# Two context attentions, a gated expert FFN and a routed expert stage

A Trainium2 kernel in raw Bass, and a series of changes to it. Each change is traced through the code, then its result is given.

The kernel keeps 16 batches of 128 rows in SBUF and runs its stages one after another, separated by `engines_meet`. Within an attention stage the compute engines together unroll a software pipeline over batches, with several batches in flight at different offsets of `b`. The tensor engine writes scores, transposes and projections into eight PSUM banks. The scalar and vector engines read those banks into SBUF, often into slots chosen by a batch index modulo 2 to 5, and the pool engine builds masked operands and normalises probabilities in SBUF. Hand-overs between compute engines inside an attention stage use named semaphores that rise by one per completed step, and `wait_ge` or `after` holds an engine until the count that fills or frees a slot or bank.

## The inputs

The reference program's inputs, by name, type and shape:

~~~text
x: float32 [16, 128, 128]
ctx_768: float32 [16, 128, 96]
L0_xattn_wq: float32 [128, 128]
L0_xattn_bq: float32 [128]
L0_xattn_wk: float32 [96, 128]
L0_xattn_bk: float32 [128]
L0_xattn_wv: float32 [96, 128]
L0_xattn_bv: float32 [128]
L0_xattn_wo: float32 [128, 128]
L0_xattn_bo: float32 [128]
L0_ffn_gate_w: float32 [8, 128]
L0_ffn_We: float32 [8, 128, 128]
L1_xattn_Wq: float32 [128, 1024]
L1_xattn_Wk: float32 [96, 1024]
L1_xattn_Wv: float32 [96, 1024]
L1_xattn_Wo: float32 [1024, 128]
L1_xattn_bo: float32 [128]
L1_xattn_q_down: float32 [128, 32]
L1_xattn_q_up: float32 [32, 1024]
L1_xattn_q_alpha: float32 [1]
L1_xattn_k_down: float32 [96, 32]
L1_xattn_k_up: float32 [32, 1024]
L1_xattn_k_alpha: float32 [1]
L1_xattn_v_down: float32 [96, 32]
L1_xattn_v_up: float32 [32, 1024]
L1_xattn_v_alpha: float32 [1]
L1_xattn_o_down: float32 [1024, 32]
L1_xattn_o_up: float32 [32, 128]
L1_xattn_o_alpha: float32 [1]
L1_xattn_Wk_ipa: float32 [96, 1024]
L1_xattn_Wv_ipa: float32 [96, 1024]
L1_ffn_router_w1: float32 [128, 128]
L1_ffn_router_w2: float32 [128, 16]
L1_ffn_w1: float32 [16, 128, 256]
L1_ffn_w2: float32 [16, 128, 256]
L1_ffn_w3: float32 [16, 256, 128]
~~~

## The kernel

This version passes the check below. Parts that the changes do not touch are left out, as marked.

~~~python
from contextlib import ExitStack
import concourse.bass as bass
from concourse import mybir
F32 = mybir.dt.float32
BF16 = mybir.dt.bfloat16
I32 = mybir.dt.int32
ALU = mybir.AluOpType
ACT = mybir.ActivationFunctionType
X = mybir.AxisListType.X
B, S, D = 16, 128, 128
C = 96
H = 16
D0 = D // H
D1 = 64
ID = H * D1
RANK = 32
IPA = 4
ORG = S - IPA
E0 = 8
E1, F1 = 16, 256
EG = E1 // 4
CAP = 32
EPS = 1e-5
CH = 4
NCH = H // CH
BANK = 512
def named(make, prefix, names):
    return type(prefix, (), {name: make(f"{prefix}_{name}") for name in names.split()})
def after(eng, sem, value):
    if not isinstance(value, int) or value >= 1:
        eng.wait_ge(sem, value)
def there(b):
    return not isinstance(b, int) or 0 <= b < B
def there_expert(e):
    return not isinstance(e, int) or e < E1
# ... lines 36 to 45 left out
def build_program(nc, T, out):
    with ExitStack() as ctx:
        def sb(name, shape, dt=F32):
            return ctx.enter_context(nc.sbuf_tensor(name, shape, dt))
        def sem(name):
            return ctx.enter_context(nc.semaphore(name))
        banks = ctx.enter_context(nc.psum_tensor("bank", [128, 8, BANK], F32))
# ... lines 53 to 55 left out
        MAXB = bank[0]
        SCB = bank[1:3]
        OB = bank[3:5]
        PB = bank[5:7]
        TB = bank[7]
        def tile_rows(i):
            return slice(32 * i, 32 * i + 32)
        def blocks(b_, rows=128):
            return b_[0:rows, :].rearrange("p (g n) -> p g n", g=CH)
# ... lines 65 to 77 left out
            def again(self):
                self.at = 0
            def take(self, shape, dt=F32):
                rows, dims = shape[0], shape[1:]
                n = 1
                for d in dims:
                    n *= d
                words = n if dt in (F32, I32) else n // 2
                assert self.at + words <= self.size, (self.at + words, self.size)
                flat = self.tile[0:rows, self.at:self.at + words]
                self.at += words
                if dt != F32:
                    flat = flat.bitcast(dt)
                letters = "abcde"[:len(dims)]
                return flat.rearrange(f"p ({' '.join(letters)}) -> p {' '.join(letters)}",
                                      **dict(zip(letters, dims)))
# ... lines 94 to 104 left out
        p0T = early.take([128, 2, CH, CH, 128])
        vm0 = early.take([128, 5, CH, 128])
        km0 = early.take([128, 3, CH, 128], BF16)
        early.take([128, 1024])
        attn0_slots = early.at
        k0T = sb("k0T", [128, 4, 128])
        q0T = sb("q0T", [128, 2, 128])
        q0_bf = sb("q0_bf", [128, 3, 128], BF16)
        xn_in = sb("xn_in", [128, 3, D])
        negmax0 = sb("negmax0", [128, 2, 128], BF16)
        negmax0T = sb("negmax0T", [128, 2, 128], BF16)
        rsum0 = sb("rsum0", [128, 2, 128])
        o0T = sb("o0T", [128, 2, 128])
# ... lines 118 to 214 left out
        ipa_v_dram = nc.dram_tensor("ipa_v_scratch", (B, 2 * IPA, 8, D), F32, kind="Internal").ap()
        block = ctx.enter_context(nc.Block())
        made = named(sem, "made", "ext consts ident hmask masks cols bias_w bias_p bias ones")
        got = named(sem, "got", "x0 x ctx0 ctx attn0 ffn0 attn1 ipa route stored")
        ln = named(sem, "ln", "stats mv veps rstd")
        phase_end = sem("phase_end")
        A = named(sem, "a", "ctx_tr cT xn xb tr xT qkv q_sb q_bf k_sb vm km qm smax maxed negT negT_sb "
                            "score exp pv rsum o proj x_new stats")
        F = named(sem, "f", "gate_tr gateT lower xn tr xT logit step ex slot y ys0 ys1 ysum x_new stats")
        W = named(sem, "w", "turned downT alpha zeros made taken out back")
        Z = named(sem, "z", "xn tr xT q q_sb k0 k1 k0_sb k1_sb v v_sb score maxed sub exp sum rsum norm turned p_sb o o_sb "
                            "proj x_new stats ipa_score ipa_step ipa_sub ipa_exp ipa_p ipa_turn ipa_pT")
        R = named(sem, "r", "wide count xn tr xT hid h logit step ex turned slot")
        G = named(sem, "g", "xn row turned oh got xg")
        X1 = named(sem, "x", "w0 w1 w2 w3 gv silu h eo eo_act eo_dve")
        w_in = (X1.w0, X1.w1, X1.w2, X1.w3)
        Y = named(sem, "y", "sum x_new stored")
        turn_bank = [bank[n] for n in (0, 3, 4, 7)]
        def down_rows(n):
            return slice(0, RANK) if n == 0 else slice(C, C + RANK)
        FOLDS = 16
        def fold_bank(s):
            return OB[s] if s < 2 else bank[(6, 7, 0, 5)[(s - 2) % 4]]
        def engines_meet(eng, n):
            eng.drain().then_inc(phase_end, 1)
            eng.wait_ge(phase_end, 5 * n)
        def dve_xn(dve, Z, b, u):
            dve.tensor_scalar(xn[:, u, :], x_all[:, b, :], mv[:, b, 0:1], rstd[:, b, :],
                              ALU.subtract, ALU.mult).then_inc(Z.xn, 1)
        def dve_residual(dve, Z, t, add):
            dve.tensor_tensor(x_all[:, t, :], add, x_all[:, t, :], ALU.add).then_inc(Z.x_new, 1)
            dve.wait_ge(Z.x_new, t + 1)
        def dve_stats(dve, Z, t):
            dve.bn_stats(stats[:, t, :], x_all[:, t, :]).then_inc(Z.stats, 1)
# ... lines 249 to 323 left out
        def _(pool):
# ... lines 325 to 332 left out
            for base, way in ((0, 1), (D0 - 1, -1)):
                pool.wait_ge(made.hmask, 1 if way == 1 else 2)
                pool.affine_select(out=hmask[:, :], in_=hmask[:, :], compare_op=ALU.is_ge, fill=0.0, base=base,
                                   pattern=[[-D0 * way, H]], channel_multiplier=way).then_inc(made.hmask, 1)
            pool.tensor_copy(ext[:, :, :], ident[:, 0:C].unsqueeze(1).broadcast_to((128, 2, C))).then_inc(made.ext, 1)
            def rstds(n, first, end):
                pool.wait_ge(ln.veps, 2 * n - 1 if first == 0 else 2 * n)
                pool.tensor_tensor(rstd[:, first:end, 0], veps[:, first:end], minus_half[:, first:end], ALU.pow)\
                    .then_inc(ln.rstd, 1)
            for g in range(CH):
                cols = own_col[:, g, :].rearrange("p (i c) -> p i c", i=4)
                pool.memset(cols, 0.0).then_inc(made.cols, 1)
                pool.wait_ge(made.cols, 2 * g + 1)
                pool.memset(cols[:, :, D0 * g:D0 * g + D0], 1.0).then_inc(made.cols, 1)
            rstds(1, 0, 4)
            pool.memset(negmax0[:, :, :], 0.0).then_inc(made.consts, 1)
            wide0 = (128, CH, 128)
            own_rows = own_row[:, :].unsqueeze(2).broadcast_to(wide0)
            pool.wait_ge(made.masks, 1)
            pool.wait_ge(made.bias, 1)
            def body(b):
                a, c = b + 4, b + 3
                if b == -3:
                    rstds(1, 4, B)
                if there(a):
                    pool.wait_ge(A.xn, a + 1)
                    pool.tensor_tensor(x_all[:, a, :], x_all[:, a, :], bias0[:, :], ALU.add).then_inc(A.xb, 1)
                if there(c):
                    pool.wait_ge(A.k_sb, c + 1)
                    after(pool, A.smax, 2 * (c - 2))
                    pool.tensor_tensor(km0[:, c % 3, :, :], k0T[:, c % 4, :].unsqueeze(1).broadcast_to(wide0), own_rows,
                                       ALU.mult).then_inc(A.km, 1)
                    pool.wait_ge(A.q_sb, c + 1)
                    after(pool, A.score, 2 * (c - 3))
                    pool.tensor_tensor(qm0[:, c % 4, :, :], q0T[:, c % 2, :].unsqueeze(1).broadcast_to(wide0), own_rows,
                                       ALU.mult).then_inc(A.qm, 1)
            for b in range(-4, B):
                body(b)
            rstds(2, 0, B - 2)
            rstds(2, B - 2, B)
            engines_meet(pool, 1)
            pool.memset(ipa_kT, 0.0).then_inc(W.zeros, 1)
            pool.memset(ipa_vT, 0.0).then_inc(W.zeros, 1)
# ... lines 376 to 384 left out
            for b in range(B):
                for n in range(CH):
                    pool.wait_ge(Z.rsum, CH * b + n + 1)
                    part = p1[:, b % 2, n, :, :]
                    pool.tensor_tensor(part, part, rsum1[:, b % 2, CH * n:CH * n + CH].unsqueeze(2).broadcast_to((128, CH, ORG)),
                                       ALU.mult).then_inc(Z.norm, 1)
            pool.memset(rw2_wide[:, :], 0.0).then_inc(R.wide, 1)
            pool.iota(count_i[:, :], [[1, 128]], base=0, channel_multiplier=0).then_inc(R.count, 1)
# ... lines 393 to 401 left out
            def body(b, u):
                pool.wait_ge(R.tr, 4)
                after(pool, G.got, b - 1)
                pool.tensor_copy(xn[:, u, :], xn_all[:, b, :]).then_inc(G.xn, 1)
# ... lines 406 to 413 left out
        def _(dve):
# ... lines 415 to 421 left out
            def first_statistics(first, end, loaded):
                dve.wait_ge(loaded, 16)
                for b in range(first, end):
                    dve_stats(dve, ln, b)
                variances(ln.stats, 1, first, end)
# ... lines 427 to 433 left out
            dve.wait_ge(made.masks, 2)
            dve.tensor_copy(pick0[:, :, :], first_row[:, :].unsqueeze(2).broadcast_to((128, CH, 128))).then_inc(made.masks, 1)
            def xn0_of(b):
                dve.tensor_scalar(xn_in[:, b % 3, :], x_all[:, b, :], mv[:, b, 0:1], rstd[:, b, :],
                                  ALU.subtract, ALU.mult).then_inc(A.xn, 1)
            dve.wait_ge(ln.rstd, 1)
            xn0_of(0)
            dve.wait_ge(got.attn0, 16 * 8)
            dve.tensor_copy(bv0_wide[:, :], bv0[:, :].broadcast_to((128, 128))).then_inc(made.bias_w, 1)
            dve.wait_ge(made.bias_p, 1)
            dve.tensor_tensor(bias0[:, :], OUT0[:, 0:D], bias0[:, :], ALU.add).then_inc(made.bias, 1)
            dve.wait_ge(made.consts, 2)
            dve.wait_ge(made.cols, 2 * CH)
            def normalize(to, first, end, rstds_done, done):
                dve.wait_ge(ln.rstd, rstds_done)
                for b in range(first, end):
                    dve.tensor_scalar(to[:, b, :], x_all[:, b, :], mv[:, b, 0:1], rstd[:, b, :],
                                      ALU.subtract, ALU.mult).then_inc(done, 1)
            def maxima(m, pair):
                dve.wait_ge(A.smax, 2 * m + pair + 1)
                after(dve, A.negT, m - 1)
                to = negmax0[:, m % 2, :].rearrange("p (i r) -> p i r", i=4)[:, 2 * pair:2 * pair + 2, 0:CH]
                dve.tensor_reduce(to, MAX0.rearrange("p i (g n) -> p i g n", g=CH), X, ALU.max, negate=True)\
                    .then_inc(A.maxed, 1)
            def body(b):
                c, n, m, t, y = b + 3, b + 1, b + 2, b - 1, b - 2
                if b == -3:
                    first_statistics(4, B, got.x)
                if there(y):
                    dve.wait_ge(A.proj, y + 1)
                if there(n):
                    dve.wait_ge(A.negT, n + 1)
                    dve.tensor_copy(negmax0T[:, n % 2, :], OUT0[:, 256:384]).then_inc(A.negT_sb, 1)
                if there(y):
                    dve.wait_ge(A.xb, y + 1)
                    dve_residual(dve, A, y, OUT0[:, 384:512])
                if there(m):
                    maxima(m, 0)
                if there(y):
                    dve_stats(dve, A, y)
                if there(c):
                    dve.wait_ge(A.qkv, c + 1)
                    dve.wait_ge(A.q_bf, c + 1)
                    if there(b + 4):
                        dve.wait_ge(A.xT, b + 5)
                    dve.tensor_tensor(vm0[:, c % 5, :, :], TURN0[:, 384:512].unsqueeze(1).broadcast_to((128, CH, 128)),
                                      own_col[:, :, :], ALU.mult).then_inc(A.vm, 1)
                if b == -3:
                    dve.wait_ge(ln.rstd, 2)
                if there(b + 5):
                    xn0_of(b + 5)
                if there(m):
                    maxima(m, 1)
                if there(t):
                    dve.wait_ge(A.pv, t + 1)
                    dve.reciprocal(rsum0[:, t % 2, :], OUT0[:, 128:256]).then_inc(A.rsum, 1)
                    dve.wait_ge(A.rsum, t + 1)
                    dve.tensor_tensor(o0T[:, t % 2, :], OUT0[:, 0:128], rsum0[:, t % 2, :], ALU.mult).then_inc(A.o, 1)
            for b in range(-4, B + 2):
                if b == B:
# ... lines 494 to 502 left out
            steps = 0
            def step(ins):
                nonlocal steps
                steps += 1
                ins.then_inc(F.step, 1)
                dve.wait_ge(F.step, steps)
            each, pairs = (128, B, E0), (128, B, E0, E0)
# ... lines 510 to 526 left out
            def body(b, u):
                t, half = b - 1, E0 // 2
                if there(b):
                    dve.wait_ge(F.y, b + 1)
                    dve.tensor_tensor(ys[:, u, half:E0, :], blocks((SCB, OB)[u][1]),
                                      ffn_w[:, b, half:E0].unsqueeze(2).broadcast_to((128, half, D)), ALU.mult)\
                        .then_inc(F.ys1, 1)
                if there(t):
                    dve.wait_ge(F.ysum, t + 1)
                    dve_residual(dve, F, t, ysum[:, 1 - u, :])
                if there(b):
                    dve.wait_ge(F.ys1, b + 1)
                    dve.wait_ge(F.ys0, 4 * b + 4)
                    dve.tensor_reduce(ysum[:, u, :], ys[:, u, :, :].rearrange("p e d -> p d e"), X, ALU.add)\
                        .then_inc(F.ysum, 1)
                if there(t):
                    dve_stats(dve, F, t)
# ... lines 544 to 553 left out
            engines_meet(dve, 2)
            dve.wait_ge(ln.rstd, 6)
            def xn1_of(b):
                dve_xn(dve, Z, b, b % 2)
            def shifted(b, n):
                got_s = bank[n][:, 0:CH * ORG].rearrange("p (c n) -> p c n", c=CH)
                dve.wait_ge(Z.score, CH * b + n + 1)
                dve.tensor_reduce(negmax1[:, b % 2, CH * n:CH * n + CH], got_s, X, ALU.max, negate=True).then_inc(Z.maxed, 1)
            def turned(t, n):
                dve.wait_ge(Z.turned, CH * t + n + 1)
                dve.tensor_copy(p1T[:, CH * n:CH * n + CH, :], blocks(bank[(4, 6, 5, 4)[n]], ORG)).then_inc(Z.p_sb, 1)
            def summed(b, n):
                dve.wait_ge(Z.exp, CH * b + n + 1)
                part = slice(CH * n, CH * n + CH)
                dve.tensor_reduce(sums1[:, b % 2, part], p1[:, b % 2, n, :, :], X, ALU.add).then_inc(Z.sum, 1)
                dve.wait_ge(Z.sum, CH * b + n + 1)
                dve.reciprocal(rsum1[:, b % 2, part], sums1[:, b % 2, part]).then_inc(Z.rsum, 1)
            def ipa_scores(f):
                dve.wait_ge(Z.ipa_score, f + 1)
                sc = bank[7][:, 0:H * IPA].rearrange("p (h j) -> p h j", h=H)
                dve.tensor_reduce(ipa_max[:, f % 2, :], sc, X, ALU.max).then_inc(Z.ipa_step, 1)
                dve.wait_ge(Z.ipa_step, f * 3 + 1)
                dve.tensor_tensor(ipa_s[:, f % 2, :, :], sc, ipa_max[:, f % 2, :].unsqueeze(2).broadcast_to((128, H, IPA)),
                                  ALU.subtract).then_inc(Z.ipa_sub, 1)
            def ipa_norm(f):
                dve.wait_ge(Z.ipa_exp, f + 1)
                dve.tensor_reduce(ipa_sum[:, f % 2, :], ipa_s[:, f % 2, :, :], X, ALU.add).then_inc(Z.ipa_step, 1)
                dve.wait_ge(Z.ipa_step, f * 3 + 2)
                dve.reciprocal(ipa_sum[:, f % 2, :], ipa_sum[:, f % 2, :]).then_inc(Z.ipa_step, 1)
                dve.wait_ge(Z.ipa_step, f * 3 + 3)
                dve.tensor_tensor(ipa_s[:, f % 2, :, :], ipa_s[:, f % 2, :, :],
                                  ipa_sum[:, f % 2, :].unsqueeze(2).broadcast_to((128, H, IPA)), ALU.mult)\
                    .then_inc(Z.ipa_p, 1)
            def body(b):
                f, t = b + 1, b - 1
                if there(b):
                    shifted(b, 0)
                if there(t):
                    turned(t, 0)
                if there(f):
                    ipa_scores(f)
                if there(b):
                    shifted(b, 1)
                if there(t):
                    turned(t, 1)
                if there(b):
                    summed(b, 0)
                    shifted(b, 2)
                if there(t):
                    turned(t, 2)
                if there(f):
                    ipa_norm(f)
                if there(b):
                    shifted(b, 3)
                if there(f):
                    dve.wait_ge(Z.k0, f + 1)
                    dve.tensor_copy(k1T[:, f % 2, 0:4, :], bank[6][:, 0:4 * ORG].rearrange("p (c n) -> p c n", c=4))\
                        .then_inc(Z.k0_sb, 1)
                if there(t):
                    turned(t, 3)
                if there(b):
                    summed(b, 1)
                    summed(b, 2)
                if there(f):
                    dve.wait_ge(Z.ipa_turn, f + 1)
                    dve.tensor_copy(ipa_pT[0:H * IPA, f % 3, :], bank[7][0:H * IPA, 0:128]).then_inc(Z.ipa_pT, 1)
                if there(b):
                    summed(b, 3)
                if there(t):
                    dve.wait_ge(Z.proj, t + 1)
                    dve_residual(dve, Z, t, bank[7][:, 0:D])
                    dve_stats(dve, Z, t)
                if there(b + 3):
                    xn1_of(b + 3)
# ... lines 628 to 690 left out
            def body(b, u):
                after(dve, G.turned, b - 1)
                for g in range(EG):
                    ins = dve.tensor_scalar(oh_bf[:, u, g, :], count[:, :], slot_at[:, b, g:g + 1], None, ALU.is_equal)
                ins.then_inc(G.row, 1)
# ... lines 696 to 706 left out
            def body(e, g, q):
                if there_expert(e + 1):
                    gated(e + 1, g, q + 1)
                for k in range(EG):
                    dve.tensor_scalar(ohw[:, e, k, :], count[:, :], slot_at[:, e, k:k + 1],
                                      slot_w[:, e, k:k + 1], ALU.is_equal, ALU.mult)
                dve.wait_ge(X1.eo, e + 1)
                for n in range(4):
                    ins = dve.tensor_copy(eo_rows(g, q, 1, n), eo_got(q, 1, n))
                ins.then_inc(X1.eo_dve, 1)
# ... lines 717 to 719 left out
            with dve.Fori(0, B // 2) as i:
                for u in range(2):
                    b = i * 2 + u
                    dve.wait_ge(Y.sum, b + 1)
                    dve.tensor_tensor(x_all[:, b, :], bank[u][:, 0:D], x_all[:, b, :], ALU.add).then_inc(Y.x_new, 1)
        @block.scalar
        def _(act):
            act.preload_act_table(ACT.Exp)
            act.wait_ge(got.attn0, 16 * 8)
            def body(b):
                a, c, n = b + 4, b + 3, b + 4
                if n < 4:
                    act.wait_ge(A.ctx_tr, n + 1)
                    act.activation(cT_all[:, 4 * n:4 * n + 4, :], blocks(SC0[:, n, :], C), ACT.Copy).then_inc(A.cT, 1)
                if there(c):
                    act.wait_ge(A.qkv, c + 1)
                if there(a):
                    act.wait_ge(A.tr, a + 1)
                    act.activation(xT[:, a % 2, :], TURN0[:, 0:128], ACT.Copy).then_inc(A.xT, 1)
                if there(c):
                    act.activation(k0T[:, c % 4, :], TURN0[:, 256:384], ACT.Identity, bias=bk0[:, :]).then_inc(A.k_sb, 1)
                    after(act, A.qm, c - 1)
                    act.activation(q0T[:, c % 2, :], TURN0[:, 128:256], ACT.Identity, bias=bq0[:, :]).then_inc(A.q_sb, 1)
                    act.activation(q0_bf[:, c % 3, :], TURN0[:, 128:256], ACT.Identity, bias=bq0[:, :]).then_inc(A.q_bf, 1)
                if there(b):
                    after(act, A.pv, b - 1)
                    for pair in range(2):
                        act.wait_ge(A.score, 2 * b + pair + 1)
                        act.activation(p0T[:, b % 2, 2 * pair:2 * pair + 2, :, :],
                                       SC0[:, 2 * pair:2 * pair + 2, :].rearrange("p i (g n) -> p i g n", g=CH), ACT.Exp,
                                       scale=float(D0) ** -0.5).then_inc(A.exp, 1)
            for b in range(-4, B):
                body(b)
            engines_meet(act, 1)
            for n in range(4):
                act.wait_ge(F.tr, n + 1)
                act.activation(xT0[:, 4 * n:4 * n + 4, :], blocks(turn_bank[n]), ACT.Copy).then_inc(F.xT, 1)
            act.wait_ge(F.step, 3)
            act.activation(ew[:, :, :], ew[:, :, :], ACT.Exp).then_inc(F.ex, 1)
            act.wait_ge(got.attn1, 16 * 19)
            act.activation(alpha[:, :], alpha[:, :], ACT.Copy, scale=1.0 / RANK).then_inc(W.alpha, 1)
            act.wait_ge(W.alpha, 1)
            act.wait_ge(W.turned, 3)
            act.wait_ge(made.ext, 1)
            for n, to in enumerate((downT[:, 0, :], ext[C:C + RANK, 0, :], ext[C:C + RANK, 1, :])):
# ... lines 765 to 770 left out
            def take(s):
                act.wait_ge(W.made, s + 1)
                got_w = fold_bank(s)
                if s < 2:
                    to, got_w = wq1T[:, 4 * s:4 * s + 4, :], blocks(got_w)
                elif s < 6:
                    w, n = (wk1, wv1)[s // 2 - 1], s % 2
                    to, got_w = w[0:C, 512 * n:512 * n + 512], got_w[0:C, :]
                elif s < 8:
                    to, got_w = wo1[:, 4 * (s - 6):4 * (s - 6) + 4, :], blocks(got_w)
                elif s < 10:
                    to, got_w = wq1[:, 512 * (s - 8):512 * (s - 8) + 512], got_w[:, :]
                elif s < 12:
                    if s == 10:
                        act.wait_ge(W.zeros, 2)
                    to, got_w = (ipa_kT, ipa_vT)[s - 10], got_w[:, :].rearrange("p (c b j) -> p c b j", c=8, b=B)
                    act.activation(to[0:64, :, :, 0, :], got_w[0:64, :, :, :], ACT.Copy)
                    to, got_w = to[64:128, :, :, 1, :], got_w[64:128, :, :, :]
                elif s < 14:
                    n = s - 12
                    to = ipa_k[:, :, 32 * n:32 * n + 32].rearrange("p b (c r) -> p c b r", c=4)
                    got_w = got_w[:, :].rearrange("p (c b r) -> p c b r", c=4, b=B)
                else:
                    to, got_w = ipa_v_rows[:, 4 * (s - 14):4 * (s - 14) + 4, :], blocks(got_w)
                scale = D1 ** -0.5 if s < 2 or 8 <= s < 10 else 1.0
                act.activation(to, got_w, ACT.Copy, scale=scale).then_inc(W.taken, 1)
            take(0)
            take(1)
# ... lines 799 to 806 left out
                    act.activation(ys[:, b % 2, e, :], blocks((SCB, OB)[b % 2][0])[:, e, :], ACT.Copy,
                                   scale=ffn_w[:, b, e:e + 1]).then_inc(F.ys0, 1)
                if 5 + b < FOLDS:
                    take(5 + b)
            engines_meet(act, 2)
            def powers(b, n):
                act.wait_ge(Z.maxed, CH * b + n + 1)
                for c in range(CH):
                    ins = act.activation(p1[:, b % 2, n, c, :], bank[n][:, ORG * c:ORG * c + ORG], ACT.Exp,
                                         bias=negmax1[:, b % 2, CH * n + c:CH * n + c + 1])
                ins.then_inc(Z.exp, 1)
            def queries(f, n):
                act.wait_ge(Z.q, 2 * f + n + 1)
                act.activation(q1T[:, f % 2, 4 * n:4 * n + 4, :], blocks(bank[5 - n]), ACT.Copy).then_inc(Z.q_sb, 1)
            def outputs(t, n):
                act.wait_ge(Z.o, 2 * t + n + 1)
                act.activation(o1T[:, 4 * n:4 * n + 4, :], blocks(bank[5 - n]), ACT.Copy).then_inc(Z.o_sb, 1)
            def values(f, n):
                act.wait_ge(Z.v, 2 * f + n + 1)
                act.activation(v1[:, f % 2, 512 * n:512 * n + 512], bank[5 + n][0:ORG, :], ACT.Copy).then_inc(Z.v_sb, 1)
            def body(b):
                f, t = b + 1, b - 1
                if there(b):
                    powers(b, 0)
                if there(f):
                    queries(f, 0)
                if there(b):
                    powers(b, 1)
                if there(f):
                    queries(f, 1)
                    act.wait_ge(Z.ipa_sub, f + 1)
                    act.activation(ipa_s[:, f % 2, :, :], ipa_s[:, f % 2, :, :], ACT.Exp).then_inc(Z.ipa_exp, 1)
                if there(b):
                    powers(b, 2)
                if there(b):
                    powers(b, 3)
                if there(t):
                    outputs(t, 0)
                if there(f):
                    act.wait_ge(Z.k1, f + 1)
                    act.activation(k1T[:, f % 2, 4:8, :], bank[6][:, 0:4 * ORG].rearrange("p (c n) -> p c n", c=4), ACT.Copy)\
                        .then_inc(Z.k1_sb, 1)
                if there(t):
                    outputs(t, 1)
                if there(b + 2):
                    act.wait_ge(Z.tr, b + 3)
                    act.activation(xT[:, b % 2, :], bank[7][:, 0:128], ACT.Copy).then_inc(Z.xT, 1)
                if there(f):
                    values(f, 0)
                    values(f, 1)
# ... lines 857 to 860 left out
            for n in range(4):
                act.wait_ge(R.tr, n + 1)
                act.activation(xT4[:, n, :, :], blocks(bank[n]), ACT.Copy).then_inc(R.xT, 1)
            for n in range(4):
                act.wait_ge(R.hid, n + 1)
# ... lines 866 to 870 left out
            def body(b, u):
                t = b - 1
                if there(b):
                    act.wait_ge(G.turned, b + 1)
                    after(act, G.got, b - 1)
                    act.activation(oh[:, u, 0:4, 0:128], blocks(bank[u]), ACT.Copy).then_inc(G.oh, 1)
                if there(t):
                    act.wait_ge(G.got, t + 1)
                    act.activation(xgT[:, t, :, :], bank[2 + (1 - u)][:, :].rearrange("p (e s) -> p e s", e=E1), ACT.Copy)\
                        .then_inc(G.xg, 1)
# ... lines 881 to 893 left out
            def body(e, g, q):
                if there_expert(e + 1):
                    silus(e + 1, g, q + 1)
                act.wait_ge(X1.eo, e + 1)
                for n in range(4):
                    ins = act.activation(eo_rows(g, q, 0, n), eo_got(q, 0, n), ACT.Copy)
                ins.then_inc(X1.eo_act, 1)
            act.drain().then_inc(X1.eo_act, 2)
            experts(act, silus, body)
            engines_meet(act, 5)
        @block.tensor
        def _(pe):
            pe.wait_ge(made.ident, 4)
            pe.wait_ge(made.ones, 1)
            def turn_ctx(n):
                pe.wait_ge(got.ctx0 if n == 0 else got.ctx, 16)
                for k in range(4):
                    mm = pe.transpose(blocks(SC0[:, n, :], C)[:, k, :], ctx_all[:, 4 * n + k, :], ident[:, :])
                mm.then_inc(A.ctx_tr, 1)
            def maxima(m, pair):
                pe.wait_ge(A.km, m + 1)
                pe.wait_ge(A.q_bf, m + 1)
                after(pe, A.maxed, 2 * m + pair - (1 - pair))
                for i in (2 * pair, 2 * pair + 1):
                    mm = pe.matmul(MAX0[:, i % 2, :], q0_bf[tile_rows(i), m % 3, :], km0[tile_rows(i), m % 3, :, :],
                                   start=True, stop=True)
                mm.then_inc(A.smax, 1)
            def scores(b):
                pe.wait_ge(A.negT_sb, b + 1)
                pe.wait_ge(A.qm, b + 1)
                pe.wait_ge(A.cT, 4)
                after(pe, A.exp, 2 * b)
                for g in range(CH):
                    for i in range(4):
                        pe.matmul(SC0[:, i, 128 * g:128 * g + 128], pick0[tile_rows(i), g, :], negmax0T[tile_rows(i), b % 2, :],
                                  start=(g == 0), stop=False)
                for i in range(4):
                    mm = pe.matmul(SC0[:, i, :], k0T[tile_rows(i), b % 4, :], qm0[tile_rows(i), b % 4, :, :],
                                   start=False, stop=True)
                    if i % 2 == 1:
                        mm.then_inc(A.score, 1)
            def values(t):
                pe.wait_ge(A.exp, 2 * t + 2)
                pe.wait_ge(A.vm, t + 1)
                after(pe, A.negT_sb, min(t + 3, B))
                after(pe, A.x_new, t)
                for part, of in ((0, vm0[:, t % 5, :, :]), (128, own_col)):
                    for g in range(CH):
                        for i in range(4):
                            mm = pe.matmul(OUT0[tile_rows(i), part:part + 128], of[:, g, tile_rows(i)],
                                           p0T[:, t % 2, i, g, :], start=(g == 0), stop=(g == CH - 1))
                mm.then_inc(A.pv, 1)
            def body(b):
                a, c, n, m, t, y = b + 4, b + 3, b + 1, b + 2, b - 1, b - 2
                if b + 4 < 4:
                    turn_ctx(b + 4)
                after(pe, A.xT, min(a, B))
                after(pe, A.vm, min(c, B))
                if there(a):
                    pe.wait_ge(A.xn, a + 1)
                    pe.transpose(TURN0[:, 0:128], xn_in[:, a % 3, :], ident[:, :]).then_inc(A.tr, 1)
                if there(c):
                    pe.wait_ge(A.xT, c + 1)
                    pe.wait_ge(A.cT, c // 4 + 1)
                    pe.matmul(TURN0[:, 256:384], wk0[:, :], cT_all[:, c, :], start=True, stop=True)
                    pe.matmul(TURN0[:, 128:256], wq0[:, :], xT[:, c % 2, :], start=True, stop=True)
                    pe.matmul(TURN0[:, 384:512], cT_all[:, c, :], wv0[:, :], start=True, stop=True).then_inc(A.qkv, 1)
                after(pe, A.o, min(y + 1, B))
                if there(n):
                    pe.wait_ge(A.maxed, 2 * n + 2)
                    pe.matmul(OUT0[:, 256:384], negmax0[:, n % 2, :], ident_bf[:, :], start=True, stop=True)\
                        .then_inc(A.negT, 1)
                if there(y):
                    pe.matmul(OUT0[:, 384:512], o0T[:, y % 2, :], wo0[:, :], start=True, stop=True).then_inc(A.proj, 1)
                if there(m):
                    maxima(m, 0)
                if there(b):
                    scores(b)
                if there(m):
                    maxima(m, 1)
                if there(t):
                    values(t)
            pe.wait_ge(got.attn0, 16 * 8)
            pe.wait_ge(made.bias_w, 1)
            pe.matmul(OUT0[:, 0:D], bv0_wide[:, :], wo0[:, :], start=True, stop=True).then_inc(made.bias_p, 1)
            pe.wait_ge(made.masks, 3)
            pe.wait_ge(made.bias, 1)
            for b in range(-4, B + 2):
                body(b)
# ... lines 983 to 985 left out
            def logits(n):
                pe.wait_ge(F.xT, n + 1)
                for b in range(4 * n, 4 * n + 4):
                    mm = pe.matmul(PB[0][:, E0 * b:E0 * b + E0], xT0[:, b, :], gateT[:, :], start=True, stop=True)
                mm.then_inc(F.logit, 1)
            for n in range(4):
                pe.wait_ge(F.xn, 4 * n + 4)
                if n == 3:
                    pe.wait_ge(F.gateT, 1)
                    logits(0)
                for k in range(4):
                    mm = pe.transpose(blocks(turn_bank[n])[:, k, :], xn0[:, 4 * n + k, :], ident[:, :])
                mm.then_inc(F.tr, 1)
            for n in range(1, 4):
                logits(n)
# ... lines 1001 to 1009 left out
            def fold(s):
# ... lines 1011 to 1044 left out
                mm.then_inc(W.made, 1)
            pe.wait_ge(F.xT, 4)
            pe.wait_ge(W.downT, 5)
            fold(0)
# ... lines 1049 to 1062 left out
                if 5 + b < FOLDS:
                    fold(5 + b)
            engines_meet(pe, 2)
            def scores(b, half):
                pe.wait_ge(Z.q_sb, 2 * b + half + 1)
                pe.wait_ge((Z.k0_sb, Z.k1_sb)[half], b + 1)
                after(pe, Z.exp, CH * (b - 1) + 2 * half + 2)
                for c in range(CH):
                    for odd in range(2):
                        rows = slice(D1 * odd, D1 * odd + D1)
                        mm = pe.matmul(bank[2 * half + odd][:, ORG * c:ORG * c + ORG], q1T[rows, b % 2, CH * half + c, :],
                                       k1T[rows, b % 2, CH * half + c, :], start=True, stop=True)
                        if c == CH - 1:
                            mm.then_inc(Z.score, 1)
            def turn(t, n, freed, count):
                pe.wait_ge(Z.norm, CH * t + n + 1)
                after(pe, freed, count)
                for c in range(CH):
                    mm = pe.transpose(blocks(bank[(4, 6, 5, 4)[n]], ORG)[:, c, :], p1[:, t % 2, n, c, :], ident[:, :])
                mm.then_inc(Z.turned, 1)
            def queries(f, n, freed, count):
                pe.wait_ge(Z.xT, f + 1)
                after(pe, freed, count)
                for c in range(4):
                    part = slice(512 * n + 128 * c, 512 * n + 128 * c + 128)
                    mm = pe.matmul(blocks(bank[5 - n])[:, c, :], wq1[:, part], xT[:, f % 2, :], start=True, stop=True)
                mm.then_inc(Z.q, 1)
# ... lines 1090 to 1109 left out
            def body(b):
                f, t = b + 1, b - 1
                if there(b):
                    scores(b, 0)
                if there(t):
                    turn(t, 0, Z.o_sb, 2 * t)
                if there(f):
                    pe.wait_ge(Z.xT, f + 1)
                    after(pe, Z.x_new, b - 1)
                    pe.matmul(bank[7][:, 0:H * IPA], xT[:, f % 2, :], ipa_k[:, f, :], start=True, stop=True)\
                        .then_inc(Z.ipa_score, 1)
                    queries(f, 0, Z.v_sb, 2 * f - 1)
                if there(t):
                    turn(t, 1, Z.v_sb, 2 * min(f, B))
                if there(f):
                    queries(f, 1, *((Z.p_sb, CH * t + 1) if there(t) else (Z.q_sb, 2 * f)))
                if there(b):
                    scores(b, 1)
                if there(t):
                    turn(t, 2, *((Z.q_sb, 2 * f + 1) if there(f) else (Z.v_sb, 2 * B - 1)))
                if there(f):
                    keys(f, 0, *((Z.p_sb, CH * t + 2) if there(t) else (Z.v_sb, 2 * f)))
                if there(t):
                    turn(t, 3, *((Z.q_sb, 2 * f + 2) if there(f) else (Z.p_sb, CH * t + 1)))
                    outputs(t, 0, Z.p_sb, CH * t + 3)
                if there(f):
                    keys(f, 1, Z.k0_sb, f + 1)
                    pe.wait_ge(Z.ipa_p, f + 1)
                    pe.transpose(bank[7][0:H * IPA, 0:128], ipa_s[:, f % 2, :, :].rearrange("p h j -> p (h j)"), ident[:, :])\
                        .then_inc(Z.ipa_turn, 1)
                if there(t):
                    outputs(t, 1, Z.p_sb, CH * t + 4)
                if there(f):
                    values(f, 0, *((Z.o_sb, 2 * t + 1) if there(t) else (Z.q_sb, 2 * f + 1)))
                if there(b + 2):
                    pe.wait_ge(Z.xn, b + 3)
                    after(pe, Z.ipa_pT, f + 1)
                    pe.transpose(bank[7][:, 0:128], xn[:, b % 2, :], ident[:, :]).then_inc(Z.tr, 1)
                if there(f):
                    values(f, 1, Z.k1_sb, f + 1)
                if there(t):
                    pe.wait_ge(Z.o_sb, 2 * t + 2)
                    after(pe, Z.xT, min(b + 3, B))
                    after(pe, Z.ipa_pT, min(f + 1, B))
                    after(pe, Z.x_new, t)
                    for c in range(8):
                        pe.matmul(bank[7][:, 0:D], o1T[:, c, :], wo1[:, c, :], start=(c == 0), stop=False)
                    if t == 0:
                        pe.wait_ge(W.back, 16 * 8)
                    pe.matmul(bank[7][:, 0:D], ipa_pT[:, t % 3, :], ipa_v[:, t, :], start=False, stop=True).then_inc(Z.proj, 1)
            for b in range(-2, B + 1):
                body(b)
            engines_meet(pe, 3)
            pe.wait_ge(R.wide, 2)
            for n in range(4):
                pe.wait_ge(R.xn, 4 * n + 4)
                for k in range(4):
                    mm = pe.transpose(blocks(bank[n])[:, k, :], xn_all[:, 4 * n + k, :], ident[:, :])
                mm.then_inc(R.tr, 1)
            for n in range(4):
                pe.wait_ge(R.xT, n + 1)
                pe.matmul(bank[n][:, :], rw1[:, :], xT4[:, n, :, :], start=True, stop=True).then_inc(R.hid, 1)
            for b in range(B):
# ... lines 1173 to 1185 left out
            def body(b, u):
                t = b - 1
                if there(b):
                    pe.wait_ge(G.row, b + 1)
                    after(pe, G.oh, b - 1)
                    for g in range(EG):
                        mm = pe.matmul(blocks(bank[u])[:, g, :], oh_bf[:, u, g, :], ident_bf[:, :],
                                       start=True, stop=True)
                    mm.then_inc(G.turned, 1)
                if there(t):
                    pe.wait_ge(G.oh, t + 1)
                    pe.wait_ge(G.xn, t + 1)
                    after(pe, G.xg, t - 1)
                    pe.matmul(bank[2 + (1 - u)][:, :], xn[:, 1 - u, :], oh[:, 1 - u, 0:4, 0:128], start=True, stop=True)\
                        .then_inc(G.got, 1)
# ... lines 1201 to 1215 left out
            def body(e, g, q):
                if there_expert(e + 1):
                    inner(e + 1, g, q + 1)
                pe.wait_ge(X1.h, 2 * e + 2)
                pe.wait_ge(X1.eo_act, e + 1)
                pe.wait_ge(X1.eo_dve, e + 1)
                for k in range(4):
                    for c in range(2):
                        mm = pe.matmul(bank[4 + 2 * (q % 2) + k // 2][:, D * (k % 2):D * (k % 2) + D],
                                       hs[:, q % 2, c, 128 * k:128 * k + 128], ew3[:, q % 4, c, :],
                                       start=(c == 0), stop=(c == 1))
                mm.then_inc(X1.eo, 1)
# ... lines 1228 to 1235 left out
def kernel(**inputs):
# ... lines 1237 to 1241 left out
    for name, value in inputs.items():
        a = _np.ascontiguousarray(value)
        arrays[f"in_{name}_dram"] = a
        tensors[name] = nc.dram_tensor(f"in_{name}_dram", a.shape, mybir.dt.from_np(a.dtype), kind="ExternalInput").ap()
    out = nc.dram_tensor("out_0_dram", (B, S, D), F32, kind="ExternalOutput").ap()
# ... lines 1247 to 1250 left out
~~~

## The check

Each version is built for the chip and then run in the instruction-level simulator with its race detector on. The run must end, and the outputs must be finite and agree with the reference within bounds. A version can fail by a data race (a PSUM bank conflict among them), a semaphore race, a deadlock, NaN or inf, wrong values, a read of memory that it has not written, or a refusal by the build. The simulator fills memory that was never written with NaN and refuses most reads of bytes that still belong to an earlier tile.

## Change 1, to the kernel above

~~~diff
--- before.py
+++ after.py
@@ -557,11 +557,12 @@
                 dve_xn(dve, Z, b, b % 2)
             def shifted(b, n):
                 got_s = bank[n][:, 0:CH * ORG].rearrange("p (c n) -> p c n", c=CH)
+                top_s = negmax1[:, b % 2, CH * n:CH * n + CH]
                 dve.wait_ge(Z.score, CH * b + n + 1)
-                dve.tensor_reduce(negmax1[:, b % 2, CH * n:CH * n + CH], got_s, X, ALU.max, negate=True).then_inc(Z.maxed, 1)
-            def turned(t, n):
-                dve.wait_ge(Z.turned, CH * t + n + 1)
-                dve.tensor_copy(p1T[:, CH * n:CH * n + CH, :], blocks(bank[(4, 6, 5, 4)[n]], ORG)).then_inc(Z.p_sb, 1)
+                dve.tensor_reduce(top_s, got_s, X, ALU.max).then_inc(Z.maxed, 1)
+                dve.wait_ge(Z.maxed, CH * b + n + 1)
+                dve.tensor_tensor(p1[:, b % 2, n, :, :], got_s, top_s.unsqueeze(2).broadcast_to((128, CH, ORG)),
+                                  ALU.subtract).then_inc(Z.sub, 1)
             def summed(b, n):
                 dve.wait_ge(Z.exp, CH * b + n + 1)
                 part = slice(CH * n, CH * n + CH)
@@ -588,19 +589,13 @@
                 f, t = b + 1, b - 1
                 if there(b):
                     shifted(b, 0)
-                if there(t):
-                    turned(t, 0)
                 if there(f):
                     ipa_scores(f)
                 if there(b):
                     shifted(b, 1)
-                if there(t):
-                    turned(t, 1)
                 if there(b):
                     summed(b, 0)
                     shifted(b, 2)
-                if there(t):
-                    turned(t, 2)
                 if there(f):
                     ipa_norm(f)
                 if there(b):
@@ -609,8 +604,6 @@
                     dve.wait_ge(Z.k0, f + 1)
                     dve.tensor_copy(k1T[:, f % 2, 0:4, :], bank[6][:, 0:4 * ORG].rearrange("p (c n) -> p c n", c=4))\
                         .then_inc(Z.k0_sb, 1)
-                if there(t):
-                    turned(t, 3)
                 if there(b):
                     summed(b, 1)
                     summed(b, 2)
@@ -810,11 +803,12 @@
                     take(5 + b)
             engines_meet(act, 2)
             def powers(b, n):
-                act.wait_ge(Z.maxed, CH * b + n + 1)
-                for c in range(CH):
-                    ins = act.activation(p1[:, b % 2, n, c, :], bank[n][:, ORG * c:ORG * c + ORG], ACT.Exp,
-                                         bias=negmax1[:, b % 2, CH * n + c:CH * n + c + 1])
-                ins.then_inc(Z.exp, 1)
+                act.wait_ge(Z.sub, CH * b + n + 1)
+                part = p1[:, b % 2, n, :, :]
+                act.activation(part, part, ACT.Exp).then_inc(Z.exp, 1)
+            def turned(t, n):
+                act.wait_ge(Z.turned, CH * t + n + 1)
+                act.activation(p1T[:, CH * n:CH * n + CH, :], blocks(bank[(4, 6, 5, 4)[n]], ORG), ACT.Copy).then_inc(Z.p_sb, 1)
             def queries(f, n):
                 act.wait_ge(Z.q, 2 * f + n + 1)
                 act.activation(q1T[:, f % 2, 4 * n:4 * n + 4, :], blocks(bank[5 - n]), ACT.Copy).then_inc(Z.q_sb, 1)
@@ -826,18 +820,26 @@
                 act.activation(v1[:, f % 2, 512 * n:512 * n + 512], bank[5 + n][0:ORG, :], ACT.Copy).then_inc(Z.v_sb, 1)
             def body(b):
                 f, t = b + 1, b - 1
+                if there(t):
+                    turned(t, 0)
                 if there(b):
                     powers(b, 0)
                 if there(f):
                     queries(f, 0)
+                if there(t):
+                    turned(t, 1)
                 if there(b):
                     powers(b, 1)
                 if there(f):
                     queries(f, 1)
                     act.wait_ge(Z.ipa_sub, f + 1)
                     act.activation(ipa_s[:, f % 2, :, :], ipa_s[:, f % 2, :, :], ACT.Exp).then_inc(Z.ipa_exp, 1)
+                if there(t):
+                    turned(t, 2)
                 if there(b):
                     powers(b, 2)
+                if there(t):
+                    turned(t, 3)
                 if there(b):
                     powers(b, 3)
                 if there(t):
@@ -1066,7 +1068,7 @@
             def scores(b, half):
                 pe.wait_ge(Z.q_sb, 2 * b + half + 1)
                 pe.wait_ge((Z.k0_sb, Z.k1_sb)[half], b + 1)
-                after(pe, Z.exp, CH * (b - 1) + 2 * half + 2)
+                after(pe, Z.sub, CH * (b - 1) + 2 * half + 2)
                 for c in range(CH):
                     for odd in range(2):
                         rows = slice(D1 * odd, D1 * odd + D1)
@@ -1126,11 +1128,11 @@
                 if there(b):
                     scores(b, 1)
                 if there(t):
-                    turn(t, 2, *((Z.q_sb, 2 * f + 1) if there(f) else (Z.v_sb, 2 * B - 1)))
+                    turn(t, 2, Z.q_sb, 2 * min(f, B - 1) + 1)
                 if there(f):
                     keys(f, 0, *((Z.p_sb, CH * t + 2) if there(t) else (Z.v_sb, 2 * f)))
                 if there(t):
-                    turn(t, 3, *((Z.q_sb, 2 * f + 2) if there(f) else (Z.p_sb, CH * t + 1)))
+                    turn(t, 3, Z.q_sb, 2 * min(f, B - 1) + 2)
                     outputs(t, 0, Z.p_sb, CH * t + 3)
                 if there(f):
                     keys(f, 1, Z.k0_sb, f + 1)
@@ -1151,7 +1153,6 @@
                     pe.wait_ge(Z.o_sb, 2 * t + 2)
                     after(pe, Z.xT, min(b + 3, B))
                     after(pe, Z.ipa_pT, min(f + 1, B))
-                    after(pe, Z.x_new, t)
                     for c in range(8):
                         pe.matmul(bank[7][:, 0:D], o1T[:, c, :], wo1[:, c, :], start=(c == 0), stop=False)
                     if t == 0:
~~~

The change subtracts each score maximum on the vector engine into `p1`, moves the `p1T` copies to the scalar engine, frees score banks on `Z.sub`, gives `turn` 2 and 3 a `Z.q_sb` wait, and drops a `Z.x_new` wait. Two things are to be checked: whether `turn(t, 3)` writes `bank[4]` only after `turned(t, 0)` has read it, and whether each projection writes `bank[7]` only after the previous residual's read.

`turn(t, 0)` and `turn(t, 3)` both write `bank[4]`, and `turned(t, 0)` reads it in between on the scalar engine. While `f` is a batch, the scalar body issues `turned(t, 0)` before `queries(f, 1)`, so `Z.q_sb` at 2f + 2 covers that read. At b = 15, t is 14 and f is 16, so `2 * min(f, B - 1) + 2` is 32. Scalar body 14 already posts 32 with `queries(15, 1)`, whereas `turned(14, 0)` opens body 15. `Z.norm` 60 rests on the exponentials of batch 14, also from body 14. `turn(14, 3)` can therefore write bank 4 on partitions still being read, a PSUM collision.

The projection loses its `Z.x_new` wait. Up to t = 13, `after(pe, Z.x_new, b - 1)` ahead of the IPA scores asks for the same count. At t = 14, `Z.o_sb` 30 follows `powers(15, 3)`, whose `Z.sub` 64 comes after residual 13. At t = 15 neither is left, a second fault in `bank[7]`. It stands in tensor body 16, behind `turn(14, 3)` in body 15, so bank 4 is met first.

Verdict: it fails with a data race.

Result: the version failed with a data race.

~~~text
PsumBankConflict: PSUM bank conflict (core 0): PE WRITE(bank) and the earlier Activation READ(bank) both use PSUM bank 4, partitions 0-31, and nothing orders them: the earlier instruction is Activation instruction #450 and engine PE is only synchronized with Activation instructions through #449. Two engines may not access one 2048-byte PSUM bank within the same 32-partition quadrant at the same time, reads included and whether or not their bytes overlap (here partitions 0-123 on Activation and 0-123 on PE): the bank is one single-ported RAM per partition and the hardware does not arbitrate. On trn2 the NEFF runs to completion and NRT reports TRAINIUM_NC_ERROR_TYPE_PSUM_COLLISION (NRT_EXEC_COMPLETED_WITH_ERR, code 1004), a colliding read can return corrupted data and a colliding Activation or DVE write is mostly dropped; measured for every pairing of a PE write, an Activation read or write and a DVE read or write in one block, clean across quadrants and across banks. Order the two with a semaphore wait, or put them on different banks. (neuron-cc's scheduler fences such pairs, in a pass concourse does not run; Tile serializes the accesses to each PSUM bank.)
[cut]
~~~

## Change 2, to the kernel above

~~~diff
--- before.py
+++ after.py
@@ -557,11 +557,12 @@
                 dve_xn(dve, Z, b, b % 2)
             def shifted(b, n):
                 got_s = bank[n][:, 0:CH * ORG].rearrange("p (c n) -> p c n", c=CH)
+                top_s = negmax1[:, b % 2, CH * n:CH * n + CH]
                 dve.wait_ge(Z.score, CH * b + n + 1)
-                dve.tensor_reduce(negmax1[:, b % 2, CH * n:CH * n + CH], got_s, X, ALU.max, negate=True).then_inc(Z.maxed, 1)
-            def turned(t, n):
-                dve.wait_ge(Z.turned, CH * t + n + 1)
-                dve.tensor_copy(p1T[:, CH * n:CH * n + CH, :], blocks(bank[(4, 6, 5, 4)[n]], ORG)).then_inc(Z.p_sb, 1)
+                dve.tensor_reduce(top_s, got_s, X, ALU.max).then_inc(Z.maxed, 1)
+                dve.wait_ge(Z.maxed, CH * b + n + 1)
+                dve.tensor_tensor(p1[:, b % 2, n, :, :], got_s, top_s.unsqueeze(2).broadcast_to((128, CH, ORG)),
+                                  ALU.subtract).then_inc(Z.sub, 1)
             def summed(b, n):
                 dve.wait_ge(Z.exp, CH * b + n + 1)
                 part = slice(CH * n, CH * n + CH)
@@ -588,19 +589,13 @@
                 f, t = b + 1, b - 1
                 if there(b):
                     shifted(b, 0)
-                if there(t):
-                    turned(t, 0)
                 if there(f):
                     ipa_scores(f)
                 if there(b):
                     shifted(b, 1)
-                if there(t):
-                    turned(t, 1)
                 if there(b):
                     summed(b, 0)
                     shifted(b, 2)
-                if there(t):
-                    turned(t, 2)
                 if there(f):
                     ipa_norm(f)
                 if there(b):
@@ -609,8 +604,6 @@
                     dve.wait_ge(Z.k0, f + 1)
                     dve.tensor_copy(k1T[:, f % 2, 0:4, :], bank[6][:, 0:4 * ORG].rearrange("p (c n) -> p c n", c=4))\
                         .then_inc(Z.k0_sb, 1)
-                if there(t):
-                    turned(t, 3)
                 if there(b):
                     summed(b, 1)
                     summed(b, 2)
@@ -810,11 +803,12 @@
                     take(5 + b)
             engines_meet(act, 2)
             def powers(b, n):
-                act.wait_ge(Z.maxed, CH * b + n + 1)
-                for c in range(CH):
-                    ins = act.activation(p1[:, b % 2, n, c, :], bank[n][:, ORG * c:ORG * c + ORG], ACT.Exp,
-                                         bias=negmax1[:, b % 2, CH * n + c:CH * n + c + 1])
-                ins.then_inc(Z.exp, 1)
+                act.wait_ge(Z.sub, CH * b + n + 1)
+                part = p1[:, b % 2, n, :, :]
+                act.activation(part, part, ACT.Exp).then_inc(Z.exp, 1)
+            def turned(t, n):
+                act.wait_ge(Z.turned, CH * t + n + 1)
+                act.activation(p1T[:, CH * n:CH * n + CH, :], blocks(bank[(4, 6, 5, 4)[n]], ORG), ACT.Copy).then_inc(Z.p_sb, 1)
             def queries(f, n):
                 act.wait_ge(Z.q, 2 * f + n + 1)
                 act.activation(q1T[:, f % 2, 4 * n:4 * n + 4, :], blocks(bank[5 - n]), ACT.Copy).then_inc(Z.q_sb, 1)
@@ -826,18 +820,26 @@
                 act.activation(v1[:, f % 2, 512 * n:512 * n + 512], bank[5 + n][0:ORG, :], ACT.Copy).then_inc(Z.v_sb, 1)
             def body(b):
                 f, t = b + 1, b - 1
+                if there(t):
+                    turned(t, 0)
                 if there(b):
                     powers(b, 0)
                 if there(f):
                     queries(f, 0)
+                if there(t):
+                    turned(t, 1)
                 if there(b):
                     powers(b, 1)
                 if there(f):
                     queries(f, 1)
                     act.wait_ge(Z.ipa_sub, f + 1)
                     act.activation(ipa_s[:, f % 2, :, :], ipa_s[:, f % 2, :, :], ACT.Exp).then_inc(Z.ipa_exp, 1)
+                if there(t):
+                    turned(t, 2)
                 if there(b):
                     powers(b, 2)
+                if there(t):
+                    turned(t, 3)
                 if there(b):
                     powers(b, 3)
                 if there(t):
@@ -1066,7 +1068,7 @@
             def scores(b, half):
                 pe.wait_ge(Z.q_sb, 2 * b + half + 1)
                 pe.wait_ge((Z.k0_sb, Z.k1_sb)[half], b + 1)
-                after(pe, Z.exp, CH * (b - 1) + 2 * half + 2)
+                after(pe, Z.sub, CH * (b - 1) + 2 * half + 2)
                 for c in range(CH):
                     for odd in range(2):
                         rows = slice(D1 * odd, D1 * odd + D1)
@@ -1151,7 +1153,6 @@
                     pe.wait_ge(Z.o_sb, 2 * t + 2)
                     after(pe, Z.xT, min(b + 3, B))
                     after(pe, Z.ipa_pT, min(f + 1, B))
-                    after(pe, Z.x_new, t)
                     for c in range(8):
                         pe.matmul(bank[7][:, 0:D], o1T[:, c, :], wo1[:, c, :], start=(c == 0), stop=False)
                     if t == 0:
~~~

The change subtracts each score maximum on the vector engine into `p1`, moves the `p1T` copies to the scalar engine, frees score banks on `Z.sub`, and removes `after(pe, Z.x_new, t)` before the projection. Two things are to be checked: whether the subtraction overwrites a `p1` slot only after `turn` has read it, and whether every projection into `bank[7]` follows the previous batch's residual read.

`shifted(b, n)` subtracts into `p1[:, b % 2, n, :, :]`, last used by batch b - 2. That batch's final reader is `turn(b - 2, n)` in tensor body b - 1, behind the pool's `Z.norm`. The subtraction waits for `Z.score` at `CH * b + n + 1`, posted by a matmul of tensor body b. The Trainium skill, "TensorE: Matmul & The Clock Gate", has matmuls complete in program order, and a transpose is one, so the slot is free.

Residual t reads `bank[7]` at the end of vector body t + 1. For projections up to t = 13, the IPA scores' `after(pe, Z.x_new, b - 1)` already asks for t. At t = 14, `Z.o_sb` 30 comes behind `powers(15, 3)`, whose `Z.sub` 64 is posted after residual 13.

At t = 15, b is 16: no IPA scores, no `powers`. `Z.o_sb` 32 rests on `turn(15, 3)`, that on `Z.norm` 64, that on `Z.rsum` 64 from `summed(15, 3)`, which vector body 15 issues before residual 14. `Z.xT` 16 and `Z.ipa_pT` 16 are older still. Projection 15 can write `bank[7]` while residual 14 reads it.

Verdict: it fails with a data race.

Result: the version failed with a data race.

~~~text
PsumBankConflict: PSUM bank conflict (core 0): PE WRITE(bank) and the earlier DVE READ(bank) both use PSUM bank 7, partitions 0-31, and nothing orders them: the earlier instruction is DVE instruction #726 and engine PE is only synchronized with DVE instructions through #725. Two engines may not access one 2048-byte PSUM bank within the same 32-partition quadrant at the same time, reads included and whether or not their bytes overlap (here partitions 0-127 on DVE and 0-127 on PE): the bank is one single-ported RAM per partition and the hardware does not arbitrate. On trn2 the NEFF runs to completion and NRT reports TRAINIUM_NC_ERROR_TYPE_PSUM_COLLISION (NRT_EXEC_COMPLETED_WITH_ERR, code 1004), a colliding read can return corrupted data and a colliding Activation or DVE write is mostly dropped; measured for every pairing of a PE write, an Activation read or write and a DVE read or write in one block, clean across quadrants and across banks. Order the two with a semaphore wait, or put them on different banks. (neuron-cc's scheduler fences such pairs, in a pass concourse does not run; Tile serializes the accesses to each PSUM bank.)
[cut]
~~~

## Change 3, to the kernel above

~~~diff
--- before.py
+++ after.py
@@ -108,6 +108,7 @@
         early.take([128, 1024])
         attn0_slots = early.at
         k0T = sb("k0T", [128, 4, 128])
+        v0T = sb("v0T", [128, 2, 128])
         q0T = sb("q0T", [128, 2, 128])
         q0_bf = sb("q0_bf", [128, 3, 128], BF16)
         xn_in = sb("xn_in", [128, 3, D])
@@ -218,7 +219,7 @@
         got = named(sem, "got", "x0 x ctx0 ctx attn0 ffn0 attn1 ipa route stored")
         ln = named(sem, "ln", "stats mv veps rstd")
         phase_end = sem("phase_end")
-        A = named(sem, "a", "ctx_tr cT xn xb tr xT qkv q_sb q_bf k_sb vm km qm smax maxed negT negT_sb "
+        A = named(sem, "a", "ctx_tr cT xn xb tr xT qkv q_sb q_bf k_sb v_sb vm km qm smax maxed negT negT_sb "
                             "score exp pv rsum o proj x_new stats")
         F = named(sem, "f", "gate_tr gateT lower xn tr xT logit step ex slot y ys0 ys1 ysum x_new stats")
         W = named(sem, "w", "turned downT alpha zeros made taken out back")
@@ -350,6 +351,7 @@
             own_rows = own_row[:, :].unsqueeze(2).broadcast_to(wide0)
             pool.wait_ge(made.masks, 1)
             pool.wait_ge(made.bias, 1)
+            pool.wait_ge(made.cols, 2 * CH)
             def body(b):
                 a, c = b + 4, b + 3
                 if b == -3:
@@ -366,6 +368,10 @@
                     after(pool, A.score, 2 * (c - 3))
                     pool.tensor_tensor(qm0[:, c % 4, :, :], q0T[:, c % 2, :].unsqueeze(1).broadcast_to(wide0), own_rows,
                                        ALU.mult).then_inc(A.qm, 1)
+                    pool.wait_ge(A.v_sb, c + 1)
+                    after(pool, A.pv, c - 4)
+                    pool.tensor_tensor(vm0[:, c % 5, :, :], v0T[:, c % 2, :].unsqueeze(1).broadcast_to(wide0), own_col[:, :, :],
+                                       ALU.mult).then_inc(A.vm, 1)
             for b in range(-4, B):
                 body(b)
             rstds(2, 0, B - 2)
@@ -443,7 +449,6 @@
             dve.wait_ge(made.bias_p, 1)
             dve.tensor_tensor(bias0[:, :], OUT0[:, 0:D], bias0[:, :], ALU.add).then_inc(made.bias, 1)
             dve.wait_ge(made.consts, 2)
-            dve.wait_ge(made.cols, 2 * CH)
             def normalize(to, first, end, rstds_done, done):
                 dve.wait_ge(ln.rstd, rstds_done)
                 for b in range(first, end):
@@ -456,7 +461,7 @@
                 dve.tensor_reduce(to, MAX0.rearrange("p i (g n) -> p i g n", g=CH), X, ALU.max, negate=True)\
                     .then_inc(A.maxed, 1)
             def body(b):
-                c, n, m, t, y = b + 3, b + 1, b + 2, b - 1, b - 2
+                n, m, t, y = b + 1, b + 2, b - 1, b - 2
                 if b == -3:
                     first_statistics(4, B, got.x)
                 if there(y):
@@ -471,13 +476,6 @@
                     maxima(m, 0)
                 if there(y):
                     dve_stats(dve, A, y)
-                if there(c):
-                    dve.wait_ge(A.qkv, c + 1)
-                    dve.wait_ge(A.q_bf, c + 1)
-                    if there(b + 4):
-                        dve.wait_ge(A.xT, b + 5)
-                    dve.tensor_tensor(vm0[:, c % 5, :, :], TURN0[:, 384:512].unsqueeze(1).broadcast_to((128, CH, 128)),
-                                      own_col[:, :, :], ALU.mult).then_inc(A.vm, 1)
                 if b == -3:
                     dve.wait_ge(ln.rstd, 2)
                 if there(b + 5):
@@ -741,6 +739,8 @@
                     after(act, A.qm, c - 1)
                     act.activation(q0T[:, c % 2, :], TURN0[:, 128:256], ACT.Identity, bias=bq0[:, :]).then_inc(A.q_sb, 1)
                     act.activation(q0_bf[:, c % 3, :], TURN0[:, 128:256], ACT.Identity, bias=bq0[:, :]).then_inc(A.q_bf, 1)
+                    after(act, A.vm, c - 1)
+                    act.activation(v0T[:, c % 2, :], TURN0[:, 384:512], ACT.Copy).then_inc(A.v_sb, 1)
                 if there(b):
                     after(act, A.pv, b - 1)
                     for pair in range(2):
@@ -948,7 +948,7 @@
                 if b + 4 < 4:
                     turn_ctx(b + 4)
                 after(pe, A.xT, min(a, B))
-                after(pe, A.vm, min(c, B))
+                after(pe, A.v_sb, min(c, B))
                 if there(a):
                     pe.wait_ge(A.xn, a + 1)
                     pe.transpose(TURN0[:, 0:128], xn_in[:, a % 3, :], ident[:, :]).then_inc(A.tr, 1)
~~~

The change has the scalar engine copy the values from `TURN0` into a new two-slot `v0T`, from which the pool engine instead of the vector engine builds `vm0`. Two things are to be checked: whether the `A.vm` and `A.pv` waits protect each `v0T` and `vm0` slot until its last reader is done, and whether `xn0_of` still overwrites an `xn_in` slot only after its transpose.

The scalar engine writes `v0T[:, c % 2, :]` after `after(act, A.vm, c - 1)`. `A.vm` rises once per pool product, so that count covers batches 0 to c - 2, and c - 2 held the slot. `vm0[:, c % 5, :, :]` last held batch c - 5; `values` posts `A.pv` with its final matmul, so c - 4 covers it. The pool's wait in body b reaches back to tensor body b - 1, whose `A.km` count b + 2 comes from pool body b - 2, so no circle forms. The copy is the last scalar read of `TURN0` in a body, and `after(pe, A.v_sb, min(c, B))` guards the rewrite. Both slots hold.

`xn0_of(b + 5)` overwrites the `xn_in` slot of batch b + 2, transposed in tensor body b - 2. Ahead of it, vector `maxima(m, 0)` with m = b + 2 waits for `A.smax` at 2m + 1, posted in tensor body b. By the Trainium skill, "TensorE: Matmul & The Clock Gate", matmuls complete in program order, so that transpose is done. Trips -4 and -3 have no `m`, but fill the unused slots 1 and 2.

Verdict: it passes the check.

Result: the version passed the check.

## Change 4, to the kernel above

~~~diff
--- before.py
+++ after.py
@@ -557,11 +557,12 @@
                 dve_xn(dve, Z, b, b % 2)
             def shifted(b, n):
                 got_s = bank[n][:, 0:CH * ORG].rearrange("p (c n) -> p c n", c=CH)
+                top_s = negmax1[:, b % 2, CH * n:CH * n + CH]
                 dve.wait_ge(Z.score, CH * b + n + 1)
-                dve.tensor_reduce(negmax1[:, b % 2, CH * n:CH * n + CH], got_s, X, ALU.max, negate=True).then_inc(Z.maxed, 1)
-            def turned(t, n):
-                dve.wait_ge(Z.turned, CH * t + n + 1)
-                dve.tensor_copy(p1T[:, CH * n:CH * n + CH, :], blocks(bank[(4, 6, 5, 4)[n]], ORG)).then_inc(Z.p_sb, 1)
+                dve.tensor_reduce(top_s, got_s, X, ALU.max).then_inc(Z.maxed, 1)
+                dve.wait_ge(Z.maxed, CH * b + n + 1)
+                dve.tensor_tensor(p1[:, b % 2, n, :, :], got_s, top_s.unsqueeze(2).broadcast_to((128, CH, ORG)),
+                                  ALU.subtract).then_inc(Z.sub, 1)
             def summed(b, n):
                 dve.wait_ge(Z.exp, CH * b + n + 1)
                 part = slice(CH * n, CH * n + CH)
@@ -588,19 +589,13 @@
                 f, t = b + 1, b - 1
                 if there(b):
                     shifted(b, 0)
-                if there(t):
-                    turned(t, 0)
                 if there(f):
                     ipa_scores(f)
                 if there(b):
                     shifted(b, 1)
-                if there(t):
-                    turned(t, 1)
                 if there(b):
                     summed(b, 0)
                     shifted(b, 2)
-                if there(t):
-                    turned(t, 2)
                 if there(f):
                     ipa_norm(f)
                 if there(b):
@@ -609,8 +604,6 @@
                     dve.wait_ge(Z.k0, f + 1)
                     dve.tensor_copy(k1T[:, f % 2, 0:4, :], bank[6][:, 0:4 * ORG].rearrange("p (c n) -> p c n", c=4))\
                         .then_inc(Z.k0_sb, 1)
-                if there(t):
-                    turned(t, 3)
                 if there(b):
                     summed(b, 1)
                     summed(b, 2)
@@ -810,11 +803,12 @@
                     take(5 + b)
             engines_meet(act, 2)
             def powers(b, n):
-                act.wait_ge(Z.maxed, CH * b + n + 1)
-                for c in range(CH):
-                    ins = act.activation(p1[:, b % 2, n, c, :], bank[n][:, ORG * c:ORG * c + ORG], ACT.Exp,
-                                         bias=negmax1[:, b % 2, CH * n + c:CH * n + c + 1])
-                ins.then_inc(Z.exp, 1)
+                act.wait_ge(Z.sub, CH * b + n + 1)
+                part = p1[:, b % 2, n, :, :]
+                act.activation(part, part, ACT.Exp).then_inc(Z.exp, 1)
+            def turned(t, n):
+                act.wait_ge(Z.turned, CH * t + n + 1)
+                act.activation(p1T[:, CH * n:CH * n + CH, :], blocks(bank[(4, 6, 5, 4)[n]], ORG), ACT.Copy).then_inc(Z.p_sb, 1)
             def queries(f, n):
                 act.wait_ge(Z.q, 2 * f + n + 1)
                 act.activation(q1T[:, f % 2, 4 * n:4 * n + 4, :], blocks(bank[5 - n]), ACT.Copy).then_inc(Z.q_sb, 1)
@@ -826,18 +820,26 @@
                 act.activation(v1[:, f % 2, 512 * n:512 * n + 512], bank[5 + n][0:ORG, :], ACT.Copy).then_inc(Z.v_sb, 1)
             def body(b):
                 f, t = b + 1, b - 1
+                if there(t):
+                    turned(t, 0)
                 if there(b):
                     powers(b, 0)
                 if there(f):
                     queries(f, 0)
+                if there(t):
+                    turned(t, 1)
                 if there(b):
                     powers(b, 1)
                 if there(f):
                     queries(f, 1)
                     act.wait_ge(Z.ipa_sub, f + 1)
                     act.activation(ipa_s[:, f % 2, :, :], ipa_s[:, f % 2, :, :], ACT.Exp).then_inc(Z.ipa_exp, 1)
+                if there(t):
+                    turned(t, 2)
                 if there(b):
                     powers(b, 2)
+                if there(t):
+                    turned(t, 3)
                 if there(b):
                     powers(b, 3)
                 if there(t):
@@ -1066,7 +1068,7 @@
             def scores(b, half):
                 pe.wait_ge(Z.q_sb, 2 * b + half + 1)
                 pe.wait_ge((Z.k0_sb, Z.k1_sb)[half], b + 1)
-                after(pe, Z.exp, CH * (b - 1) + 2 * half + 2)
+                after(pe, Z.sub, CH * (b - 1) + 2 * half + 2)
                 for c in range(CH):
                     for odd in range(2):
                         rows = slice(D1 * odd, D1 * odd + D1)
~~~

The change subtracts each score maximum on the vector engine into `p1`, runs one scalar-engine exponential per group in place, moves the `p1T` copies to the scalar engine, and frees score banks on `Z.sub`. Two things are to be checked: whether the subtraction overwrites a `p1` slot only after `turn` has read it, and whether the new scalar-engine order of `turned`, `powers` and `queries` avoids a circular wait.

`shifted(b, n)` writes `p1[:, b % 2, n, :, :]` after waiting for `Z.score` at `CH * b + n + 1`. That count is posted by a matmul in tensor body b, while the slot's previous reader, `turn(b - 2, n)`, is in tensor body b - 1. The Trainium skill, "TensorE: Matmul & The Clock Gate", states that matmuls complete in program order, and a transpose is a matmul. `turn` itself followed the pool's `Z.norm`, so no user of the old slot remains.

The tensor engine's `queries(f, 1)` needs `Z.p_sb` at `CH * t + 1`; `turned(t, 0)` opens the scalar body. `turn(t, 2)` and `turn(t, 3)` need `Z.q_sb` at 2f + 1 and 2f + 2; both `queries` copies precede `turned(t, 2)`. `powers(b, 2)` needs `shifted(b, 2)`, which stands behind `summed(b, 0)` and thus behind `powers(b, 0)`. `shifted(b, 3)` stands behind `ipa_norm(f)`, whose `Z.ipa_exp` is posted before `powers(b, 2)`. At b = 15 `f` is gone, and `turn(14, 3)` waits for `Z.p_sb` 57 from `turned(14, 0)`. Each scalar count awaited here comes from an earlier scalar instruction, so no circle forms.

Verdict: it passes the check.

Result: the version passed the check.
